# A change to a kernel

A Trainium2 kernel in raw Bass. Each change is traced through the code before it is run; then its result is given, and at the end why.

## The inputs

From the reference program:

~~~python
kernel_name = 'mk_metaformer_d1_conv_nhwc1024_r4_d81d26'
~~~

The reference program's inputs, by name, type and shape:

~~~text
x: float32 [1, 64, 32, 256]
L0_conv_pairs: float32 [1, 32, 32, 32]
L0_conv_ln_m_g: float32 [64]
L0_conv_ln_m_b: float32 [64]
L0_conv_ln_p_g: float32 [32]
L0_conv_ln_p_b: float32 [32]
L0_conv_Wq: float32 [64, 64]
L0_conv_Wk: float32 [64, 64]
L0_conv_Wv: float32 [64, 64]
L0_conv_Wg: float32 [64, 64]
L0_conv_bg: float32 [64]
L0_conv_Wb: float32 [32, 8]
L0_conv_Wo: float32 [64, 64]
L0_conv_bo: float32 [64]
L0_ffn_router_w: float32 [256, 8]
L0_ffn_router_b: float32 [8]
L0_ffn_gate_w: float32 [8, 256, 512]
L0_ffn_gate_b: float32 [8, 512]
L0_ffn_up_w: float32 [8, 256, 512]
L0_ffn_up_b: float32 [8, 512]
L0_ffn_down_w: float32 [8, 512, 256]
L0_ffn_down_b: float32 [8, 256]
~~~

## The kernel

This version passes the check below. Parts that the changes do not touch are left out, as marked.

~~~python
import concourse.bass as bass
from concourse import mybir
from contextlib import ExitStack
D_MODEL = 64
N_SEQ = 32
L_COL = 256
HEADS = 8
D_HEAD = D_MODEL // HEADS
P_DIM = 32
EXPERTS = 8
FF = 512
P = 128
N_HALF = N_SEQ // 2
QUADS = N_HALF // 4
L_HALF = L_COL // 2
GROUP = 4
CHUNK = 16
PAIR = 2 * CHUNK
PAIRS = L_COL // PAIR
TOK = CHUNK * N_SEQ
VCOL = D_HEAD + 1
Q_SCALE = float(D_HEAD) ** -0.5
TOKENS = D_MODEL * N_SEQ
TILES = TOKENS // P
TOP_K = 2
SLOTS = P
BLOCKS = (TOKENS * TOP_K + EXPERTS * (SLOTS - 1)) // SLOTS
BODY = (BLOCKS - 3) // 4
W_EXP = 2 * 2 * FF + (FF // P) * L_COL
W_PIECE = W_EXP // 3
ASSIGN = TILES * TOP_K
PIECES = 4
PIECE = ASSIGN // PIECES
EPS_COL = 1e-6
EPS_TOK = 1e-5
def build(nc, x, pairs, ln_m_g, ln_m_b, ln_p_g, ln_p_b, Wq, Wk, Wv, Wg, bg, Wb, Wo, bo,
          router_w, router_b, gate_w, gate_b, up_w, up_b, down_w, down_b, out):
    fp32, fp16, i32 = mybir.dt.float32, mybir.dt.float16, mybir.dt.int32
    ALU, ACT, AX = mybir.AluOpType, mybir.ActivationFunctionType, mybir.AxisListType
    ctx = ExitStack()
    with ctx:
        def sb(name, shape, dt=fp32):
            return ctx.enter_context(nc.sbuf_tensor(name, shape, dt))
        def sem(name):
            return ctx.enter_context(nc.semaphore(name))
# ... lines 46 to 66 left out
        bias_t = sb("bias_t", [64, 2 * P], fp16)
        pick = sb("pick", [64, P], fp16)
        head_mask = sb("head_mask", [P, GROUP])
        kb_head = sb("kb_head", [P, GROUP])
# ... lines 71 to 78 left out
        before = k_lo[:, 384:512]
        banks = ctx.enter_context(nc.psum_tensor("bank", [P, 8, 512], fp32))
        bank = [banks[:, i, :] for i in range(8)]
# ... lines 82 to 117 left out
        g_col, b_col, bo_col, bg_col, qb_col, kb_col, vb_col, gb_col = (small[:, 144 + i:145 + i] for i in range(8))
        v_tile = [v_t[:, i, :].rearrange("p (t h b c) -> p t h b c", t=8, h=HEADS, b=GROUP) for i in range(2)]
        N_TABLES = 11
        N_CONST, N_PAR, N_CENTER, N_ONES, N_PREP = 10, 18, 7, 2 + 2 * 4, 1 + 1 + 1 + 1 + 2
# ... lines 122 to 124 left out
        rw_sb = small[:, 192:208].rearrange("p (c e) -> p c e", c=2)
# ... lines 126 to 136 left out
        ws_flat = w_stage[:].rearrange("p k w -> p (k w)")
        def two(flat, at, size, dt=None, parts=None):
            out2 = []
            for i in range(2):
                t = flat[:, at + size * i:at + size * (i + 1)]
                t = t.bitcast(dt) if dt else t
                out2.append(t.rearrange("p (c t) -> p c t", c=parts) if parts else t)
            return out2
# ... lines 145 to 192 left out
        def steps(eng, signal):
            count = [0]
            def step(ins):
                ins.then_inc(signal, 1)
                count[0] += 1
                eng.wait_ge(signal, count[0])
                return count[0]
            return step
        names = """
            const_p const_v z_in0 z_in1 dve_step x_in0 x_in1 x_in2 x_in3 par_in pairs_in pair_par_in r_in
            w_in0 w_in1 w_in2 w_prep ones_ready pair_v pool_pair root_out table_loaded
            stats_ready mean_ready negm_ready xcol_dve xcol_act cen_ready sq_ready sum_ready pair_stats
            ztok_ready zhi_ready zlo_pool zlo_dve ztr_ready zst_act zst_dve
            pe_prep pe_bias vec_copied bias_copied
            q_ps k_ps v_ps g_ps s_ps av_ps at_ps wo_ps
            q_ready k_ready max_ready sub_ready exp_ready et_ready v_ready
            rden_ready norm_ready gate_ready gate_one gated_ready x1_ready w_hi_done w_hi_pool w_lo_done
            rw_ready rt_ps rt_sb logit_ps lt_ready lt_ps rs_ready xn_act xn_pool rows_out x1_out
            route_p sel_ready route_ps shift_ready prob_ready den_ready wfirst_ready w_ready
            block_ready values_pool place_ready tab_ps tables_ready bias_rows up_rows zero_ready pad_out
# ... lines 213 to 215 left out
        token_rows = nc.dram_tensor("token_rows", (TOKENS, L_COL), fp32, kind="Internal").ap()
# ... lines 217 to 219 left out
        def _(sp):
# ... lines 221 to 224 left out
            for h in range(2):
# ... lines 226 to 230 left out
                sp.dma_start(wo_half[rows, :], Wo).then_inc(s["par_in"], 16)
            sp.dma_start(rw_sb, router_w.rearrange("(c p) e -> p c e", p=P)).then_inc(s["r_in"], 16)
            sp.dma_start(rb_row, router_b.partition_broadcast(P)).then_inc(s["r_in"], 16)
            def load_weights(e):
                parts = (gate_w[e].rearrange("(c p) i -> p c i", p=P), up_w[e].rearrange("(c p) i -> p c i", p=P),
                         down_w[e].rearrange("(c p) l -> p c l", p=P))
                for k in range(3):
                    if e >= 1:
                        if k < 2:
                            sp.wait_ge(s["w_hi_done"], 2 * (e - 1) + k + 1)
                        sp.wait_ge(s["w_lo_done"], 3 * (e - 1) + k + 1)
                    c = 2 if k < 2 else 4
                    sp.dma_start(w_stage[:, k, :].rearrange("p (c i) -> p c i", c=c),
                                 parts[k]).then_inc(s[f"w_in{k}"], 16)
            def copy_tokens(j):
                if j == 4:
                    sp.wait_ge(s["zst_dve"], 1 + QUADS)
                if j >= 4:
                    sp.wait_ge(s["g_ps"], j - 1)
                sp.dma_start(z_pair[j % 2], z_flat[:, PAIR * N_SEQ * j:PAIR * N_SEQ * (j + 1)])\
                    .then_inc(s[f"z_in{j % 2}"], 16)
            load_weights(0)
            sp.wait_ge(s["zst_act"], QUADS - 1)
            sp.wait_ge(s["zst_dve"], 1)
            copy_tokens(2)
            copy_tokens(3)
# ... lines 257 to 296 left out
        def _(pool):
            const = steps(pool, s["const_p"])
            def eye(t):
                const(pool.memset(t, 0.0))
                const(pool.affine_select(out=t, in_=t, compare_op=ALU.not_equal, fill=1.0, base=0,
                                         pattern=[[-1, t.shape[1]]], channel_multiplier=1))
# ... lines 303 to 321 left out
            for t in v_tile:
                for u in range(4):
                    ones(pool.memset(t[32 * u:32 * u + 32, :, :, u, D_HEAD], 1.0))
            pool.wait_ge(s["pair_v"], 1)
            pair(pool.tensor_tensor(pr[0], pr[0], rstd_b, ALU.mult))
            def prepare_weights():
                pool.wait_ge(s["par_in"], 16 * N_PAR)
                prep(pool.tensor_scalar(w_fold, w_raw, g_col, None, ALU.mult))
            def split_weights():
                prep(pool.tensor_tensor(w_lo[0:64, :], w_fold[0:64, :], w_hi[0:64, :], ALU.subtract))
                for b in range(2):
                    rows = slice(64 * b, 64 * b + 64)
                    prep(pool.tensor_scalar(wo_half2[rows, b, :], wo_half[rows, :], 0.5, None, ALU.mult))
# ... lines 335 to 341 left out
            def gate_plus_one(j):
                pool.wait_ge(s["gate_ready"], j + 1)
                pool.tensor_scalar(gate[:, j % 2, :], gate[:, j % 2, :], 1.0, None, ALU.add).then_inc(s["gate_one"], 1)
            def weights_low(e, pieces):
                for k in pieces:
                    pool.wait_ge(s["w_hi_done"], 2 * e + k + 1)
                    hi = w_exp[:, bass.ds(e * 2 * W_EXP + k * W_PIECE, W_PIECE)]
                    lo = w_exp[:, bass.ds(e * 2 * W_EXP + W_EXP + k * W_PIECE, W_PIECE)]
                    pool.tensor_tensor(lo, w_stage[:, k, :], hi, ALU.subtract).then_inc(s["w_lo_done"], 1)
            def weights_split(e):
                k = 2
                pool.wait_ge(s[f"w_in{k}"], 16 * (e + 1))
                pool.tensor_copy(w_exp[:, bass.ds(e * 2 * W_EXP + k * W_PIECE, W_PIECE)], w_stage[:, k, :])\
                    .then_inc(s["w_hi_pool"], 1)
                pool.wait_ge(s["w_hi_pool"], e + 1)
                hi = w_exp[:, bass.ds(e * 2 * W_EXP + k * W_PIECE, W_PIECE)]
                lo = w_exp[:, bass.ds(e * 2 * W_EXP + W_EXP + k * W_PIECE, W_PIECE)]
                pool.tensor_tensor(lo, w_stage[:, k, :], hi, ALU.subtract).then_inc(s["w_lo_done"], 1)
            def pool_step(j):
                if j == 0:
                    gate_plus_one(0)
                weights_low(j, [0])
                if j + 1 < PAIRS:
                    gate_plus_one(j + 1)
                weights_low(j, [1])
                weights_split(j)
# ... lines 368 to 371 left out
            def table(ins):
                ins.then_inc(s["route_p"], 1)
                n_r[0] += 1
                pool.wait_ge(s["route_p"], n_r[0])
# ... lines 376 to 394 left out
            pool.wait_ge(s["prob_ready"], 1)
            pool.tensor_scalar(r_den, r_exp, 1.0, None, ALU.add).then_inc(s["den_ready"], 1)
            weight = steps(pool, s["w_ready"])
            pool.wait_ge(s["wfirst_ready"], 1)
# ... lines 399 to 402 left out
            for piece in range(PIECES):
                if piece == PIECES // 2:
                    pool.tensor_tensor(r_values[:, TILES:, 0:BLOCKS], r_block[:, TILES:, :],
                                       tid_f.unsqueeze(2).broadcast_to([P, TILES, BLOCKS]), ALU.mult)                        .then_inc(s["values_pool"], 1)
                cols = slice(PIECE * piece, PIECE * (piece + 1))
                for part, w in ((1, r_wh), (2, r_wl)):
# ... lines 409 to 415 left out
            def gather(b):
                if b >= 2:
                    pool.wait_ge(s["xt_ps"], b - 1)
                pool.indirect_dma_start(xg[b % 2], None, token_rows,
                                        bass.IndirectOffsetOnAxis(t_gather[:, b:b + 1], 0))\
                    .then_inc(s[f"x_got{b % 2}"], 16)
            def scatter(b):
                landed = [pool.value_load(t_landed[i][0:1, b:b + 1], min_val=16, max_val=8 * BLOCKS + 8)
                          for i in range(2)] if b >= 2 else []
                pool.wait_ge(s["y_ready"], b + 1)
                if b == 1:
                    pool.wait_ge(s["y_landed0"], 16)
                for i in range(len(landed)):
                    pool.wait_ge(s[f"y_landed{i}"], landed[i])
                pool.indirect_dma_start(out, bass.IndirectOffsetOnAxis(t_scatter[:, b:b + 1], 0), yw[b % 2], None,
                                        compute_op=ALU.add).then_inc(s[f"y_landed{b % 2}"], 16)
            for b in range(3):
                gather(b)
# ... lines 434 to 440 left out
        def _(pe):
            def keep_warm(count, free_bank=bank[7]):
                for _ in range(count):
                    pe.matmul(free_bank[:], ident_h[:], ones_h[:].unsqueeze(1).broadcast_to([P, 4, P]),
                              start=True, stop=True)
            def fold_vectors():
                pe.wait_ge(s["par_in"], 16 * N_PAR)
                for h in range(2):
                    for k in range(4):
                        pe.matmul(bank[7][64 * h:64 * h + 64, k:k + 1], w_raw[0:64, 64 * k:64 * k + 64],
                                  b_col[0:64, :], start=True, stop=True)
                pe.wait_ge(s["r_in"], 32)
                for c in range(2):
                    mm = pe.matmul(bank[7][:, 8:16], minus_mean, rw_sb[:, c, :], start=(c == 0), stop=(c == 1))
                mm.then_inc(s["pe_prep"], 1)
            def pair_bias():
                pe.wait_ge(s["pair_v"], 2)
                pe.wait_ge(s["pair_par_in"], 12 * 16)
                for i in range(N_SEQ):
                    rows = slice(32 * (i // 8), 32 * (i // 8) + 32)
                    out_v = bank[6][rows, 0:64].rearrange("p (h i) -> p h i", i=8)
                    mm = pe.matmul(out_v[:, :, i % 8], pr[1][rows, i % 8, :], wb_sb[rows, :], start=True, stop=True)
                mm.then_inc(s["pe_bias"], 1)
            def centre(k):
                h, q = stages[k]
                if k < QUADS:
                    pe.wait_ge(s["xcol_act"] if q == 1 else s["xcol_dve"], {0: 4, 2: 8, 1: 4, 3: 10}[q])
                    if q == 3:
                        pe.wait_ge(s["xcol_act"], 6)
                if k == QUADS + 2:
                    pe.wait_ge(s["bias_copied"], 8)
                if k == QUADS + 3:
                    pe.wait_ge(s["vec_copied"], 1)
                for i in range(4):
                    mm = pe.matmul(bank[k][:, P * i:P * i + P], x_col[q][i][:, L_HALF * h:L_HALF * h + L_HALF],
                                   center, start=True, stop=True)
                mm.then_inc(s["cen_ready"], 1)
            def stack_tokens(k):
                pe.wait_ge(s["zlo_dve"] if k % 2 else s["zlo_pool"], k // 2 + 1)
                if k >= QUADS:
                    pe.wait_ge(s["ztok_ready"], 2 * QUADS)
                if k >= QUADS + 2:
                    pe.wait_ge(s["zst_dve"], k - QUADS)
                dst = stacked[k].bitcast(fp16)
                for t in range(8):
                    mm = pe.transpose(dst[:, P * t:P * t + P], z_parts[k][:, t, :, :].rearrange("p s d -> p (s d)"),
                                      ident_h[:])
                mm.then_inc(s["ztr_ready"], 1)
            pe.wait_ge(s["const_p"], N_CONST)
            pe.wait_ge(s["const_v"], N_CENTER)
            pair_bias()
            fold_vectors()
            for k in range(2 * QUADS):
                centre(k)
            for k in range(QUADS):
                stack_tokens(k)
            def tokens_of(j, par):
                return z_flat[:, PAIR * N_SEQ * j:PAIR * N_SEQ * (j + 1)] if isinstance(j, int) else z_pair[par]
            def project(j, z, first=False):
                if first:
                    pe.wait_ge(s["w_prep"], N_PREP)
                    pe.wait_ge(s["zst_act"], QUADS - 1)
                    pe.wait_ge(s["zst_dve"], 1)
                else:
                    pe.wait_ge(s["v_ready"], GROUP * j)
                    pe.wait_ge(s["gate_ready"], j)
                for k, ready in ((0, "q_ps"), (1, "k_ps")):
                    for w, st in ((w_hi, True), (w_lo, False)):
                        for c in range(2):
                            mm = pe.matmul(bank[k if first else 4 + k][64 * c:64 * c + 64, :],
                                           w[:, 64 * k:64 * k + 64],
                                           z[:, TOK * c:TOK * c + TOK], start=st, stop=not st)
                    mm.then_inc(s[ready], 1)
            def values(j, z):
                pe.wait_ge(s["q_ready"], j + 1)
                for t in range(8):
                    for w, st in ((w_hi, True), (w_lo, False)):
                        mm = pe.matmul(bank[4][:, D_MODEL * t:D_MODEL * t + D_MODEL],
                                       z[:, P * t:P * t + P], w[:, 128:192], start=st, stop=not st)
                mm.then_inc(s["v_ps"], 1)
            def gates(j, z):
                pe.wait_ge(s["k_ready"], GROUP * (j + 1))
                for w, st in ((w_hi, True), (w_lo, False)):
                    for c in range(2):
                        mm = pe.matmul(bank[5][64 * c:64 * c + 64, :], w[:, 192:256],
                                       z[:, TOK * c:TOK * c + TOK]
                                       .rearrange("p (q u n) -> p u q n", q=4, u=4), start=st, stop=not st)
                mm.then_inc(s["g_ps"], 1)
            def scores(j, par, first=False):
                pe.wait_ge(s["k_ready"], GROUP * (j + 1))
                if not first:
                    pe.wait_ge(s["sub_ready"], 2 * j)
                for c in range(2):
                    for g in range(2):
                        pe.matmul(bank[2 * c + g], pick[:],
                                  bias_t[:, P * g:P * g + P].unsqueeze(1).broadcast_to([64, 4, P]),
                                  start=True, stop=False, skip_group_check=True)
                for q in range(4):
                    for u in range(4):
                        i = 4 * q + u
                        for c in range(2):
                            for g in range(2):
                                r0 = 64 * c + 32 * g
                                mm = pe.matmul(bank[2 * c + g][32 * u:32 * u + 32, P * q:P * q + P],
                                               q_sb[par][r0:r0 + 32, 32 * i:32 * i + 32],
                                               k_exp[r0:r0 + 32, :, 32 * i:32 * i + 32],
                                               start=False, stop=True, skip_group_check=True)
                mm.then_inc(s["s_ps"], 1)
            def attend(j, c, par, first=False):
                pe.wait_ge(s["et_ready"], 2 * j + c + 1)
                if c == 0:
                    pe.wait_ge(s["v_ready"], GROUP * (j + 1))
                if not (first and c == 0):
                    pe.wait_ge(s["norm_ready"], 2 * j + c)
                av = bank[6][:, 0:4 * HEADS * VCOL].rearrange("p (u h v) -> p u h v", u=4, h=HEADS)
                for h in range(HEADS):
                    for q in range(4):
                        mm = pe.matmul(av[32 * q:32 * q + 32, :, h, :],
                                       e_t[:, c, h // 4, P * q + 32 * (h % 4):P * q + 32 * (h % 4) + 32],
                                       v_tile[par][:, 4 * c + q, h, :, :], start=True, stop=True)
                mm.then_inc(s["av_ps"], 1)
            def turn_result(j):
                pe.wait_ge(s["norm_ready"], 2 * (j + 1))
                pe.wait_ge(s["x1_ready"], 1 + j)
                for u in range(4):
                    mm = pe.transpose(bank[7][:, P * u:P * u + P], att_n[:, u, :, :].rearrange("p c v -> p (c v)"),
                                      ident[:])
                mm.then_inc(s["at_ps"], 1)
            def project_out(j):
                pe.wait_ge(s["gated_ready"], j + 1)
                turned = att_t[:].rearrange("p (u q h n) -> p h q u n", u=4, q=4, h=2)
                for c in range(2):
                    for h in range(2):
                        mm = pe.matmul(bank[7][64 * h:64 * h + 64, 256 * c:256 * c + 256], wo_half2[:, c, :],
                                       turned[:, h], start=True, stop=True)
                mm.then_inc(s["wo_ps"], 1)
            def pe_step(j, par, first=False):
                z = tokens_of(j + 1, 1 - par)
                if not isinstance(j, int):
                    pe.wait_ge(s[f"z_in{1 - par}"], 8 * (j + 1) if par else 8 * j)
                project(j + 1, z)
                if not first:
                    turn_result(j - 1)
                values(j + 1, z)
                if not first:
                    project_out(j - 1)
                attend(j, 0, par, first=first)
                scores(j + 1, 1 - par)
                gates(j + 1, z)
                attend(j, 1, par)
            z = tokens_of(0, 0)
            project(0, z, first=True)
            pe.wait_ge(s["ztok_ready"], 2 * QUADS)
            values(0, z)
            for k in range(QUADS, 2 * QUADS):
                stack_tokens(k)
            scores(0, 0, first=True)
            gates(0, z)
            pe_step(0, 0, first=True)
            with pe.Fori(0, PAIRS // 2 - 1) as i:
                pe_step(2 * i + 1, 1)
                pe_step(2 * i + 2, 0)
            def router_tokens(c, k):
                if c == 1:
                    pe.wait_ge(s["rt_sb"], k + 1)
                for t in range(4):
                    mm = pe.transpose(bank[k][:, P * t:P * t + P], x_rows[:, 4 * k + t, P * c:P * c + P], ident[:])
                mm.then_inc(s["rt_ps"], 1)
            def router_logits(c, k):
                pe.wait_ge(s["rt_sb"], 4 * c + k + 1)
                mm = pe.matmul(bank[4][32 * k:32 * k + 32, :], rw_pad[:, c, :], x_t[c][k], start=(c == 0),
                               stop=(c == 1), skip_group_check=True)
                if c == 1 and k == 3:
                    mm.then_inc(s["logit_ps"], 1)
# ... lines 615 to 661 left out
            GU = [[bank[0], bank[1]], [bank[2], bank[3]]]
            XT, HT, YB = bank[4], bank[5], bank[6]
            expert_reg = [pe.alloc_register(f"pe_expert{i}") for i in range(2)]
            def load_expert(b, par):
                pe.reg_load(expert_reg[par], t_expert[0:1, bass.ds(b, 1)])
            def weights_of(par):
                return pe.snap(expert_reg[par], min_val=0, max_val=EXPERTS - 1) * (2 * W_EXP)
            def tokens_in(turn, par, first=False):
                b = 2 * turn + par
                pe.wait_ge(s[f"x_got{par}"], 16 * (turn + 1))
                if not first:
                    pe.wait_ge(s["xl_ready"], b)
                for c in range(2):
                    mm = pe.transpose(XT[:, P * c:P * c + P], xg[par][:, P * c:P * c + P], ident[:])
                mm.then_inc(s["xt_ps"], 1)
            def hidden(b, par, k, e, first=False):
                if k == 0:
                    pe.wait_ge(s["xl_ready"], b + 1)
                if not first:
                    pe.wait_ge(s["gadd_ready"] if k == 0 else s["uadd_ready"], b - 1)
                n = 0
                for xs, w in ((x_hi, 0), (x_hi, 1), (x_lo, 0)):
# ... lines 684 to 689 left out
            def hidden_turned(b, par, first=False):
                pe.wait_ge(s["h_ready"], b + 1)
                if not first:
                    pe.wait_ge(s["hl_ready"], b)
                for c in range(4):
                    mm = pe.transpose(HT[:, P * c:P * c + P], h_sb[par][:, P * c:P * c + P], ident[:])
                mm.then_inc(s["ht_ps"], 1)
# ... lines 697 to 741 left out
        def _(act):
# ... lines 743 to 745 left out
            for i in range(4):
                rows = slice(32 * i, 32 * i + 32)
                act.dma_start(pair_g[rows, :], ln_p_g.rearrange("(c a) -> c a", a=1)).then_inc(s["pair_par_in"], 16)
                act.dma_start(pair_b[rows, :], ln_p_b.rearrange("(c a) -> c a", a=1)).then_inc(s["pair_par_in"], 16)
                act.dma_start(wb_sb[rows, :], Wb).then_inc(s["pair_par_in"], 16)
            act.wait_ge(s["pair_stats"], 16)
            act.wait_ge(s["const_v"], N_CENTER)
# ... lines 753 to 756 left out
            for n in (4, 5, 6, 7, 14, 15):
                act.activation(x_col[n // 4][n % 4], x_rows[:, n, :], ACT.Identity, bias=neg_mean[:, n:n + 1],
                               scale=rs_col[:, n:n + 1]).then_inc(s["xcol_act"], 1)
            def squared(k):
                act.wait_ge(s["cen_ready"], k + 1)
                if k >= QUADS:
                    act.wait_ge(s["sum_ready"], k - QUADS + 1)
                act.activation(squares[k % QUADS], bank[k], ACT.Square, scale=1.0 / 8).then_inc(s["sq_ready"], 1)
            def token_roots(h):
                act.wait_ge(s["sum_ready"], QUADS * (h + 1))
                act.activation(sd_all[h], sum_tok[h], ACT.Sqrt, bias=eps_tok).then_inc(s["root_out"], 1)
            def high_parts(k):
                act.wait_ge(s["ztok_ready"], k + 1)
                act.activation(z_parts[k][:, :, 0, :], z_tok[k].rearrange("p (t d) -> p t d", t=8),
                               ACT.Copy).then_inc(s["zhi_ready"], 1)
            def stack_out(k):
                h, q = stages[k]
                act.wait_ge(s["ztr_ready"], k + 1)
                act.activation(z_stack_v[:, h, :, :, 4 * q:4 * q + 4],
                               stacked[k].bitcast(fp16).rearrange("p (i h l) -> p l h i", i=4, h=2),
                               ACT.Copy).then_inc(s["zst_act"], 1)
            for k in range(QUADS):
                squared(k)
            token_roots(0)
            for k in range(QUADS, 2 * QUADS):
                squared(k)
            for k in range(QUADS):
                high_parts(k)
            for k in range(QUADS - 1):
                stack_out(k)
            def values_out(j):
                act.wait_ge(s["v_ps"], j + 1)
                if j == 0:
                    act.wait_ge(s["ones_ready"], N_ONES)
                if j >= 2:
                    act.wait_ge(s["av_ps"], 2 * (j - 1))
                for u in range(GROUP):
                    rows = slice(32 * u, 32 * u + 32)
                    act.activation(v_tile[j % 2][rows, :, :, u, 0:D_HEAD],
                                   bank[4][rows, :].rearrange("p (t h c) -> p t h c", t=8, h=HEADS),
                                   ACT.Copy).then_inc(s["v_ready"], 1)
            def gate_tanh(j):
                act.wait_ge(s["g_ps"], j + 1)
                if j >= 2:
                    act.wait_ge(s["gated_ready"], j - 1)
                act.activation(gate[:, j % 2, :], bank[5], ACT.Tanh, bias=gb_col, scale=0.5)\
                    .then_inc(s["gate_ready"], 1)
            def queries_out(j):
                act.wait_ge(s["q_ps"], j + 1)
                if j >= 2:
                    act.wait_ge(s["s_ps"], j - 1)
                act.activation(q_sb[j % 2], bank[4 if j else 0], ACT.Identity, bias=qb_col, scale=Q_SCALE)\
                    .then_inc(s["q_ready"], 1)
            def keys_out(j):
                act.wait_ge(s["k_ps"], j + 1)
                if j >= 1:
                    act.wait_ge(s["s_ps"], j)
                for h in range(GROUP):
                    act.activation(k_exp[:, h, :], bank[5 if j else 1], ACT.Identity, bias=kb_head[:, h:h + 1],
                                   scale=head_mask[:, h:h + 1]).then_inc(s["k_ready"], 1)
            def exps(j, c):
                act.wait_ge(s["sub_ready"], 2 * j + c + 1)
                act.activation(s_exp[:, c, :, :], s_exp[:, c, :, :], ACT.Exp).then_inc(s["exp_ready"], 1)
            def weights_high(e, k):
                act.wait_ge(s[f"w_in{k}"], 16 * (e + 1))
                act.activation(w_exp[:, bass.ds(e * 2 * W_EXP + k * W_PIECE, W_PIECE)], w_stage[:, k, :],
                               ACT.Copy).then_inc(s["w_hi_done"], 1)
            def act_step(j):
                more = j + 1 < PAIRS
                if more:
                    queries_out(j + 1)
                exps(j, 0)
                if more:
                    keys_out(j + 1)
                exps(j, 1)
                weights_high(j, 0)
                if more:
                    values_out(j + 1)
                    gate_tanh(j + 1)
                weights_high(j, 1)
            token_roots(1)
            queries_out(0)
            keys_out(0)
            for k in range(QUADS, 2 * QUADS):
                high_parts(k)
            values_out(0)
            gate_tanh(0)
            for j in range(PAIRS):
                act_step(j)
            def tokens_out(c, k):
                act.wait_ge(s["rt_ps"], 4 * c + k + 1)
                act.activation(x_t[c][k], bank[k][:], ACT.Copy).then_inc(s["rt_sb"], 1)
            tokens_out(0, 0)
            tokens_out(0, 1)
            tokens_out(0, 2)
            tokens_out(0, 3)
            def normalised(n):
                act.activation(xn[:, n, :], x_rows[:, n, :], ACT.Identity, bias=neg_mean[:, n:n + 1],
                               scale=rs_col[:, n:n + 1]).then_inc(s["xn_act"], 1)
# ... lines 856 to 862 left out
            act.wait_ge(s["logit_ps"], 1)
            act.activation(logit_t, bank[4][:], ACT.Copy).then_inc(s["lt_ready"], 1)
            act.wait_ge(s["rs_ready"], 1)
            for n in range(TILES - 4):
# ... lines 867 to 870 left out
            def tokens_high(b, par, first=False):
                act.wait_ge(s["xt_ps"], b + 1)
                if not first:
                    act.wait_ge(s["gu_ps"], 2 * (b - 1))
                act.activation(x_hi[par], bank[4][:, 0:L_COL].rearrange("p (c t) -> p c t", c=2),
                               ACT.Copy).then_inc(s["xh_ready"], 1)
            def silu(b, par, first=False):
                act.wait_ge(s["gadd_ready"], b + 1)
                if not first:
                    act.wait_ge(s["h_ready"], b - 1)
                act.activation(g_silu[par], g_sum[par], ACT.Silu).then_inc(s["silu_ready"], 1)
            def hidden_high(b, par, first=False):
                act.wait_ge(s["ht_ps"], b + 1)
                act.activation(h_hi[par], bank[5][:].rearrange("p (c t) -> p c t", c=4),
                               ACT.Copy).then_inc(s["hh_ready"], 1)
            def weigh(b, par, first=False):
                act.wait_ge(s["yadd_ready"], b + 1)
                if b >= 2:
                    act.wait_ge(s[f"y_landed{b % 2}"], 16 * (b // 2))
                act.activation(yw[par], y_sum[par], ACT.Copy, scale=t_weight[:, bass.ds(b, 1)])\
                    .then_inc(s["y_ready"], 1)
            def act_block(b, par, first=False, more=2):
                hidden_high(b, par, first=first)
                if more >= 1:
                    silu(b + 1, 1 - par, first=first)
                if more >= 2:
                    tokens_high(b + 2, par)
                weigh(b, par, first=first)
# ... lines 899 to 907 left out
        def _(dve):
            step = steps(dve, s["dve_step"])
            n_v = [0]
            def const(ins):
                ins.then_inc(s["const_v"], 1)
                n_v[0] += 1
            def rsqrt(k, y, v, eps, sd, t, ready):
                dve.wait_ge(s["root_out"], k + 1)
                step(dve.reciprocal(y, sd))
                step(dve.scalar_tensor_tensor(out=t, in0=v, scalar=eps, in1=y, op0=ALU.add, op1=ALU.mult))
                step(dve.scalar_tensor_tensor(out=t, in0=t, scalar=-0.5, in1=y, op0=ALU.mult, op1=ALU.mult))
                last = dve.scalar_tensor_tensor(out=y, in0=t, scalar=1.5, in1=y, op0=ALU.add, op1=ALU.mult)
                if ready:
                    last.then_inc(ready, 1)
                else:
                    step(last)
# ... lines 924 to 945 left out
            def statistics(rows, done):
                for n in rows:
                    dve.bn_stats(bn[:, n, :], x_rows[:, n, :]).then_inc(s["stats_ready"], 1)
                dve.wait_ge(s["stats_ready"], done + len(rows))
                for n in rows:
                    dve.bn_aggr(mv[:, n, :], bn[:, n, :]).then_inc(s["mean_ready"], 1)
# ... lines 952 to 957 left out
            step(dve.transpose(pr[1].rearrange("p i c -> p (i c)"), pr[0].rearrange("p i c -> p (i c)")))
            dve.wait_ge(s["pair_par_in"], 12 * 16)
            dve.tensor_scalar(pr[1], pr[1], pair_g, pair_b, ALU.mult, ALU.add).then_inc(s["pair_v"], 1)
            rsqrt(1, rs_col, mv[:, :, 1], EPS_COL, sd_col, tmp_col, None)
            dve.scalar_tensor_tensor(out=neg_mean, in0=mv[:, :, 0], scalar=-1.0, in1=rs_col, op0=ALU.mult,
                                     op1=ALU.mult).then_inc(s["negm_ready"], 1)
            def columns(q, count=4):
                for i in range(count):
                    n = 4 * q + i
                    dve.tensor_scalar(x_col[q][i], x_rows[:, n, :], mv[:, n, 0:1], rs_col[:, n:n + 1],
                                      ALU.subtract, ALU.mult).then_inc(s["xcol_dve"], 1)
            columns(0)
            columns(2)
            columns(3, 2)
            dve.wait_ge(s["pe_bias"], 1)
            bias_v = [bias_t[32 * i:32 * i + 32, :].rearrange("p (h i) -> p h i", i=N_SEQ) for i in range(2)]
            for i in range(4):
                rows, cols = slice(32 * i, 32 * i + 32), slice(8 * i, 8 * i + 8)
                dve.tensor_copy(bias_v[0][:, :, cols], bank[6][rows, 0:64].rearrange("p (h i) -> p h i", i=8))\
                    .then_inc(s["bias_copied"], 1)
            dve.wait_ge(s["bias_copied"], 4)
            for i in range(4):
                rows, cols = slice(32 * i, 32 * i + 32), slice(8 * i, 8 * i + 8)
                dve.tensor_tensor(bias_v[1][:, :, cols], bank[6][rows, 0:64].rearrange("p (h i) -> p h i", i=8),
                                  bias_v[0][:, :, cols], ALU.subtract).then_inc(s["bias_copied"], 1)
            dve.wait_ge(s["pe_prep"], 1)
            step(dve.tensor_scalar(qb_col, bank[7][:, 0:1], Q_SCALE, None, ALU.mult))
            step(dve.tensor_copy(kb_col, bank[7][:, 1:2]))
            step(dve.tensor_scalar(kb_head[:], head_mask[:], kb_col, None, ALU.mult))
            step(dve.tensor_copy(vb_col, bank[7][:, 2:3]))
            step(dve.tensor_scalar(gb_col, bank[7][:, 3:4], bg_col, 0.5, ALU.add, ALU.mult))
            dve.tensor_tensor(rw_sb, rw_sb, bank[7][:, 8:16].unsqueeze(1).broadcast_to([P, 2, EXPERTS]),
                              ALU.add).then_inc(s["vec_copied"], 1)
            def token_sums(h):
                for k in range(QUADS * h, QUADS * (h + 1)):
                    dve.wait_ge(s["sq_ready"], k + 1)
                    dve.tensor_reduce(sum_tok[h][:, 8 * (k % QUADS):8 * (k % QUADS) + 8],
                                      squares[k % QUADS].rearrange("p (t d) -> p t d", t=8),
                                      AX.X, ALU.add).then_inc(s["sum_ready"], 1)
            def token_norms(h):
                dve.wait_ge(s["sum_ready"], QUADS * (h + 1))
                rsqrt(2 + h, rs_tok[h], sum_tok[h], EPS_TOK, sd_all[h], tmp_tok[h], None)
                for k in range(QUADS * h, QUADS * (h + 1)):
                    r = rs_tok[h][:, 8 * (k % QUADS):8 * (k % QUADS) + 8].unsqueeze(2).broadcast_to([P, 8, D_MODEL])
                    dve.tensor_tensor(z_tok[k].rearrange("p (t d) -> p t d", t=8),
                                      bank[k].rearrange("p (t d) -> p t d", t=8), r,
                                      ALU.mult).then_inc(s["ztok_ready"], 1)
            def low_part(k):
                dve.wait_ge(s["zhi_ready"], k + 1)
                dve.tensor_tensor(z_parts[k][:, :, 1, :], z_tok[k].rearrange("p (t d) -> p t d", t=8),
                                  z_parts[k][:, :, 0, :], ALU.subtract).then_inc(s["zlo_dve"], 1)
            def stack_out(k):
                h, q = stages[k]
                dve.wait_ge(s["ztr_ready"], k + 1)
                dve.tensor_copy(z_stack_v[:, h, :, :, 4 * q:4 * q + 4],
                                stacked[k].bitcast(fp16).rearrange("p (i h l) -> p l h i", i=4, h=2))\
                    .then_inc(s["zst_dve"], 1)
            token_sums(0)
            token_norms(0)
            low_part(1)
            low_part(3)
            token_sums(1)
            stack_out(3)
            token_norms(1)
            low_part(5)
            low_part(7)
            def row_maxes(j, c):
                dve.wait_ge(s["s_ps"], j + 1)
                dve.tensor_reduce(maxes[:, c, :], banks[:, 2 * c:2 * c + 2, :].rearrange("p g (a m) -> p (g a) m", m=N_SEQ),
                                  AX.X, ALU.max).then_inc(s["max_ready"], 1)
            def soften(j, c):
                dve.wait_ge(s["max_ready"], 2 * j + c + 1)
                if j >= 1:
                    dve.wait_ge(s["et_ready"], 2 * (j - 1) + c + 1)
                rows = "p g (a m) -> p (g a) m"
                dve.tensor_tensor(s_exp[:, c, :, :].rearrange(rows, m=N_SEQ),
                                  banks[:, 2 * c:2 * c + 2, :].rearrange(rows, m=N_SEQ),
                                  maxes[:, c, :].unsqueeze(2).broadcast_to([P, 2 * CHUNK, N_SEQ]),
                                  ALU.subtract).then_inc(s["sub_ready"], 1)
            def turn(j, c):
                dve.wait_ge(s["exp_ready"], 2 * j + c + 1)
                if j >= 1:
                    dve.wait_ge(s["av_ps"], 2 * (j - 1) + c + 1)
                dve.transpose(e_t[:, c, :, :].rearrange("p g t -> p (g t)"),
                              s_exp[:, c, :, :].rearrange("p g t -> p (g t)")).then_inc(s["et_ready"], 1)
            def normalise(j, c):
                dve.wait_ge(s["av_ps"], 2 * j + c + 1)
                av = bank[6][:, 0:4 * HEADS * VCOL].rearrange("p (u h v) -> p u h v", u=4, h=HEADS)
                rd = rden[:, c, :].rearrange("p (u h) -> p u h", u=4)
                dve.reciprocal(rd, av[:, :, :, D_HEAD]).then_inc(s["rden_ready"], 1)
                dve.wait_ge(s["rden_ready"], 2 * j + c + 1)
                if j >= 1:
                    dve.wait_ge(s["at_ps"], j)
                dve.tensor_tensor(att_n[:, :, c, :].rearrange("p u (h d) -> p u h d", h=HEADS), av[:, :, :, 0:D_HEAD],
                                  rd.unsqueeze(3).broadcast_to([P, 4, HEADS, D_HEAD]),
                                  ALU.mult).then_inc(s["norm_ready"], 1)
            def apply_gate(j):
                dve.wait_ge(s["at_ps"], j + 1)
                dve.wait_ge(s["gate_one"], j + 1)
                if j >= 1:
                    dve.wait_ge(s["wo_ps"], j)
                dve.scalar_tensor_tensor(out=att_t[:], in0=bank[7], scalar=vb_col, in1=gate[:, j % 2, :],
                                         op0=ALU.add, op1=ALU.mult).then_inc(s["gated_ready"], 1)
            def add_rows(j):
                dve.wait_ge(s["wo_ps"], j + 1)
                dst = x_rows[:, :, PAIR * j:PAIR * (j + 1)]
                dve.scalar_tensor_tensor(out=dst, in0=bank[7].rearrange("p (l n) -> p n l", l=PAIR),
                                         scalar=bo_col, in1=dst, op0=ALU.add, op1=ALU.add).then_inc(s["x1_ready"], 1)
            def dve_step(j):
                if j >= 1:
                    normalise(j - 1, 0)
                row_maxes(j, 0)
                soften(j, 0)
                if j >= 1:
                    normalise(j - 1, 1)
                row_maxes(j, 1)
                if j >= 1:
                    apply_gate(j - 1)
                turn(j, 0)
                soften(j, 1)
                if j >= 1:
                    add_rows(j - 1)
                turn(j, 1)
            for k in range(QUADS, 2 * QUADS):
                stack_out(k)
            dve.sem_inc(s["x1_ready"], 1)
            for j in range(PAIRS):
                dve_step(j)
            normalise(PAIRS - 1, 0)
            normalise(PAIRS - 1, 1)
            dve.memset(rw_pad, 0.0).then_inc(s["rw_ready"], 1)
            dve.wait_ge(s["rw_ready"], 1)
            dve.tensor_copy(rw_pad[:, :, 0:EXPERTS], rw_sb).then_inc(s["rw_ready"], 1)
            head, tail = slice(0, L_COL - 2 * PAIR), slice(L_COL - 2 * PAIR, L_COL)
            dve.wait_ge(s["x1_ready"], 1 + PAIRS - 2)
            for n in range(TILES // 2):
# ... lines 1094 to 1133 left out
            step(dve.tensor_tensor(r_sel.rearrange("p (e n) -> p n e", e=EXPERTS), r_top[:, 0], r_top[:, 1], ALU.add))
            dve.tensor_tensor_scan(r_incl, r_keep, r_sel, 0.0, ALU.mult, ALU.add).then_inc(s["sel_ready"], 1)
            dve.tensor_tensor(r_exp, r_m2, r_m1, ALU.subtract).then_inc(s["shift_ready"], 1)
            dve.wait_ge(s["route_ps"], 1)
# ... lines 1138 to 1194 left out
            def tokens_low(b, par, first=False):
                dve.wait_ge(s["xh_ready"], b + 1)
                dve.tensor_tensor(x_lo[par], bank[4][:, 0:L_COL].rearrange("p (c t) -> p c t", c=2), x_hi[par],
                                  ALU.subtract).then_inc(s["xl_ready"], 1)
            def expert_of(b):
                return dve.value_load(t_expert[0:1, bass.ds(b, 1)], min_val=0, max_val=EXPERTS - 1)
            def gate_bias(b, par, e, first=False):
                dve.wait_ge(s["gu_ps"], 2 * b + 1)
                if not first:
                    dve.wait_ge(s["silu_ready"], b - 1)
                dve.tensor_tensor(g_sum[par], bank[2 * par][:], gate_b_all[:, bass.ds(e * FF, FF)], ALU.add)\
                    .then_inc(s["gadd_ready"], 1)
            def up_bias(b, par, e, first=False):
                dve.wait_ge(s["gu_ps"], 2 * b + 2)
                dve.tensor_tensor(u_sum[par], bank[2 * par + 1][:], up_b_all[:, bass.ds(e * FF, FF)], ALU.add)\
                    .then_inc(s["uadd_ready"], 1)
            def gated(b, par, first=False):
                dve.wait_ge(s["silu_ready"], b + 1)
                dve.wait_ge(s["uadd_ready"], b + 1)
                if not first:
                    dve.wait_ge(s["ht_ps"], b - 1)
                dve.tensor_tensor(h_sb[par], g_silu[par], u_sum[par], ALU.mult).then_inc(s["h_ready"], 1)
            def hidden_low(b, par):
                dve.wait_ge(s["hh_ready"], b + 1)
                dve.tensor_tensor(h_lo[par], bank[5][:].rearrange("p (c t) -> p c t", c=4), h_hi[par],
                                  ALU.subtract).then_inc(s["hl_ready"], 1)
            def down_bias(b, par, e, first=False):
                dve.wait_ge(s["y_ps"], b + 1)
                dve.tensor_tensor(y_sum[par], bank[6][:, 0:L_COL], down_b_all[:, bass.ds(e * L_COL, L_COL)], ALU.add)\
                    .then_inc(s["yadd_ready"], 1)
            def dve_block(b, par, first=False, more=2):
                if more >= 1:
                    e1 = expert_of(b + 1)
                    gate_bias(b + 1, 1 - par, e1, first=first)
                hidden_low(b, par)
                if more >= 1:
                    up_bias(b + 1, 1 - par, e1)
                if more >= 2:
                    tokens_low(b + 2, par)
                if more >= 1:
                    gated(b + 1, 1 - par, first=first)
                down_bias(b, par, expert_of(b), first=first)
# ... lines 1237 to 1250 left out
_INS = ['x', 'L0_conv_pairs', 'L0_conv_ln_m_g', 'L0_conv_ln_m_b', 'L0_conv_ln_p_g', 'L0_conv_ln_p_b', 'L0_conv_Wq',
# ... lines 1252 to 1254 left out
def kernel(**inputs):
# ... lines 1256 to 1261 left out
    for name in _INS:
        a = _np.ascontiguousarray(inputs[name])
        arrays[f"in_{name}_dram"] = a
        args.append(nc.dram_tensor(f"in_{name}_dram", a.shape, _mybir.dt.from_np(a.dtype), kind="ExternalInput").ap())
    args.append(nc.dram_tensor("out_dram", (TOKENS + SLOTS, L_COL), _mybir.dt.float32, kind="ExternalOutput").ap())
# ... lines 1267 to 1270 left out
~~~

## The check

Each version is built for the chip and then run in the instruction-level simulator with its race detector on. The run must end, and the outputs must be finite and agree with the reference within bounds. A version can fail by a data race, a semaphore race, a deadlock, NaN or inf, wrong values, a read of memory that it has not written, or a refusal by the build. The simulator fills memory that was never written with NaN and refuses most reads of bytes that still belong to an earlier tile.

## Change 1, to the kernel above

~~~diff
--- before.py
+++ after.py
@@ -203,7 +203,7 @@
             w_in0 w_in1 w_in2 w_prep ones_ready pair_v pool_pair root_out table_loaded
             stats_ready mean_ready negm_ready xcol_dve xcol_act cen_ready sq_ready sum_ready pair_stats
             ztok_ready zhi_ready zlo_pool zlo_dve ztr_ready zst_act zst_dve
-            pe_prep pe_bias vec_copied bias_copied
+            pe_prep pe_bias vec_copied bias_high bias_copied
             q_ps k_ps v_ps g_ps s_ps av_ps at_ps wo_ps
             q_ready k_ready max_ready sub_ready exp_ready et_ready v_ready
             rden_ready norm_ready gate_ready gate_one gated_ready x1_ready w_hi_done w_hi_pool w_lo_done
@@ -244,7 +244,8 @@
                                  parts[k]).then_inc(s[f"w_in{k}"], 16)
             def copy_tokens(j):
                 if j == 4:
-                    sp.wait_ge(s["zst_dve"], 1 + QUADS)
+                    sp.wait_ge(s["zst_dve"], 3)
+                    sp.wait_ge(s["zst_act"], QUADS + 1)
                 if j >= 4:
                     sp.wait_ge(s["g_ps"], j - 1)
                 sp.dma_start(z_pair[j % 2], z_flat[:, PAIR * N_SEQ * j:PAIR * N_SEQ * (j + 1)])\
@@ -455,7 +456,6 @@
                 mm.then_inc(s["pe_prep"], 1)
             def pair_bias():
                 pe.wait_ge(s["pair_v"], 2)
-                pe.wait_ge(s["pair_par_in"], 12 * 16)
                 for i in range(N_SEQ):
                     rows = slice(32 * (i // 8), 32 * (i // 8) + 32)
                     out_v = bank[6][rows, 0:64].rearrange("p (h i) -> p h i", i=8)
@@ -468,7 +468,7 @@
                     if q == 3:
                         pe.wait_ge(s["xcol_act"], 6)
                 if k == QUADS + 2:
-                    pe.wait_ge(s["bias_copied"], 8)
+                    pe.wait_ge(s["bias_copied"], 4)
                 if k == QUADS + 3:
                     pe.wait_ge(s["vec_copied"], 1)
                 for i in range(4):
@@ -479,8 +479,10 @@
                 pe.wait_ge(s["zlo_dve"] if k % 2 else s["zlo_pool"], k // 2 + 1)
                 if k >= QUADS:
                     pe.wait_ge(s["ztok_ready"], 2 * QUADS)
-                if k >= QUADS + 2:
-                    pe.wait_ge(s["zst_dve"], k - QUADS)
+                if k == QUADS + 2:
+                    pe.wait_ge(s["zst_dve"], 2)
+                if k == QUADS + 3:
+                    pe.wait_ge(s["zst_act"], QUADS)
                 dst = stacked[k].bitcast(fp16)
                 for t in range(8):
                     mm = pe.transpose(dst[:, P * t:P * t + P], z_parts[k][:, t, :, :].rearrange("p s d -> p (s d)"),
@@ -488,12 +490,17 @@
                 mm.then_inc(s["ztr_ready"], 1)
             pe.wait_ge(s["const_p"], N_CONST)
             pe.wait_ge(s["const_v"], N_CENTER)
+            pe.wait_ge(s["pair_v"], 1)
+            keep_warm(12)
             pair_bias()
+            for k in range(QUADS):
+                centre(k)
             fold_vectors()
-            for k in range(2 * QUADS):
+            for k in range(QUADS, 2 * QUADS - 1):
                 centre(k)
             for k in range(QUADS):
                 stack_tokens(k)
+            centre(2 * QUADS - 1)
             def tokens_of(j, par):
                 return z_flat[:, PAIR * N_SEQ * j:PAIR * N_SEQ * (j + 1)] if isinstance(j, int) else z_pair[par]
             def project(j, z, first=False):
@@ -528,7 +535,9 @@
                 mm.then_inc(s["g_ps"], 1)
             def scores(j, par, first=False):
                 pe.wait_ge(s["k_ready"], GROUP * (j + 1))
-                if not first:
+                if first:
+                    pe.wait_ge(s["bias_copied"], 8)
+                else:
                     pe.wait_ge(s["sub_ready"], 2 * j)
                 for c in range(2):
                     for g in range(2):
@@ -590,12 +599,14 @@
                 attend(j, 1, par)
             z = tokens_of(0, 0)
             project(0, z, first=True)
+            keep_warm(12, bank[3])
+            scores(0, 0, first=True)
             pe.wait_ge(s["ztok_ready"], 2 * QUADS)
             values(0, z)
+            gates(0, z)
             for k in range(QUADS, 2 * QUADS):
                 stack_tokens(k)
-            scores(0, 0, first=True)
-            gates(0, z)
+            pe.wait_ge(s["zst_act"], QUADS + 1)
             pe_step(0, 0, first=True)
             with pe.Fori(0, PAIRS // 2 - 1) as i:
                 pe_step(2 * i + 1, 1)
@@ -775,10 +786,18 @@
                 act.activation(z_stack_v[:, h, :, :, 4 * q:4 * q + 4],
                                stacked[k].bitcast(fp16).rearrange("p (i h l) -> p l h i", i=4, h=2),
                                ACT.Copy).then_inc(s["zst_act"], 1)
+            def bias_high():
+                act.wait_ge(s["pe_bias"], 1)
+                bias_v = bias_t[0:32, :].rearrange("p (h i) -> p h i", i=N_SEQ)
+                for i in range(4):
+                    rows, cols = slice(32 * i, 32 * i + 32), slice(8 * i, 8 * i + 8)
+                    act.activation(bias_v[:, :, cols], bank[6][rows, 0:64].rearrange("p (h i) -> p h i", i=8),
+                                   ACT.Copy).then_inc(s["bias_high"], 1)
+            bias_high()
             for k in range(QUADS):
                 squared(k)
             token_roots(0)
-            for k in range(QUADS, 2 * QUADS):
+            for k in range(QUADS, 2 * QUADS - 1):
                 squared(k)
             for k in range(QUADS):
                 high_parts(k)
@@ -803,6 +822,8 @@
                     .then_inc(s["gate_ready"], 1)
             def queries_out(j):
                 act.wait_ge(s["q_ps"], j + 1)
+                if j == 0:
+                    act.wait_ge(s["vec_copied"], 1)
                 if j >= 2:
                     act.wait_ge(s["s_ps"], j - 1)
                 act.activation(q_sb[j % 2], bank[4 if j else 0], ACT.Identity, bias=qb_col, scale=Q_SCALE)\
@@ -834,13 +855,16 @@
                     values_out(j + 1)
                     gate_tanh(j + 1)
                 weights_high(j, 1)
-            token_roots(1)
+            squared(2 * QUADS - 1)
             queries_out(0)
             keys_out(0)
+            token_roots(1)
             for k in range(QUADS, 2 * QUADS):
                 high_parts(k)
             values_out(0)
             gate_tanh(0)
+            stack_out(QUADS + 1)
+            stack_out(QUADS + 3)
             for j in range(PAIRS):
                 act_step(j)
             def tokens_out(c, k):
@@ -969,25 +993,12 @@
             columns(0)
             columns(2)
             columns(3, 2)
-            dve.wait_ge(s["pe_bias"], 1)
             bias_v = [bias_t[32 * i:32 * i + 32, :].rearrange("p (h i) -> p h i", i=N_SEQ) for i in range(2)]
-            for i in range(4):
-                rows, cols = slice(32 * i, 32 * i + 32), slice(8 * i, 8 * i + 8)
-                dve.tensor_copy(bias_v[0][:, :, cols], bank[6][rows, 0:64].rearrange("p (h i) -> p h i", i=8))\
-                    .then_inc(s["bias_copied"], 1)
-            dve.wait_ge(s["bias_copied"], 4)
+            dve.wait_ge(s["bias_high"], 4)
             for i in range(4):
                 rows, cols = slice(32 * i, 32 * i + 32), slice(8 * i, 8 * i + 8)
                 dve.tensor_tensor(bias_v[1][:, :, cols], bank[6][rows, 0:64].rearrange("p (h i) -> p h i", i=8),
                                   bias_v[0][:, :, cols], ALU.subtract).then_inc(s["bias_copied"], 1)
-            dve.wait_ge(s["pe_prep"], 1)
-            step(dve.tensor_scalar(qb_col, bank[7][:, 0:1], Q_SCALE, None, ALU.mult))
-            step(dve.tensor_copy(kb_col, bank[7][:, 1:2]))
-            step(dve.tensor_scalar(kb_head[:], head_mask[:], kb_col, None, ALU.mult))
-            step(dve.tensor_copy(vb_col, bank[7][:, 2:3]))
-            step(dve.tensor_scalar(gb_col, bank[7][:, 3:4], bg_col, 0.5, ALU.add, ALU.mult))
-            dve.tensor_tensor(rw_sb, rw_sb, bank[7][:, 8:16].unsqueeze(1).broadcast_to([P, 2, EXPERTS]),
-                              ALU.add).then_inc(s["vec_copied"], 1)
             def token_sums(h):
                 for k in range(QUADS * h, QUADS * (h + 1)):
                     dve.wait_ge(s["sq_ready"], k + 1)
@@ -1012,12 +1023,22 @@
                 dve.tensor_copy(z_stack_v[:, h, :, :, 4 * q:4 * q + 4],
                                 stacked[k].bitcast(fp16).rearrange("p (i h l) -> p l h i", i=4, h=2))\
                     .then_inc(s["zst_dve"], 1)
+            def copy_vectors():
+                dve.wait_ge(s["pe_prep"], 1)
+                step(dve.tensor_scalar(qb_col, bank[7][:, 0:1], Q_SCALE, None, ALU.mult))
+                step(dve.tensor_copy(kb_col, bank[7][:, 1:2]))
+                step(dve.tensor_scalar(kb_head[:], head_mask[:], kb_col, None, ALU.mult))
+                step(dve.tensor_copy(vb_col, bank[7][:, 2:3]))
+                step(dve.tensor_scalar(gb_col, bank[7][:, 3:4], bg_col, 0.5, ALU.add, ALU.mult))
+                dve.tensor_tensor(rw_sb, rw_sb, bank[7][:, 8:16].unsqueeze(1).broadcast_to([P, 2, EXPERTS]),
+                                  ALU.add).then_inc(s["vec_copied"], 1)
             token_sums(0)
             token_norms(0)
             low_part(1)
             low_part(3)
+            copy_vectors()
+            stack_out(3)
             token_sums(1)
-            stack_out(3)
             token_norms(1)
             low_part(5)
             low_part(7)
@@ -1078,8 +1099,8 @@
                 if j >= 1:
                     add_rows(j - 1)
                 turn(j, 1)
-            for k in range(QUADS, 2 * QUADS):
-                stack_out(k)
+            stack_out(QUADS)
+            stack_out(QUADS + 2)
             dve.sem_inc(s["x1_ready"], 1)
             for j in range(PAIRS):
                 dve_step(j)
~~~

### Trace

1. Hunks, in the diff's order.
- Names: adds semaphore `bias_high`.
- SP `copy_tokens(4)`: `zst_dve` 5 becomes `zst_dve` 3 plus `zst_act` 5.
- PE `pair_bias`: drops the `pair_par_in` wait.
- PE `centre(6)`: `bias_copied` 8 becomes 4.
- PE `stack_tokens`: k=6 waits `zst_dve` 2, k=7 waits `zst_act` 4.
- PE start: `pair_v` 1, `keep_warm(12)` on bank 7, `centre(0..3)` before `fold_vectors`, `centre(7)` after `stack_tokens(0..3)`.
- PE `scores(first)`: adds `bias_copied` 8.
- PE order after `project(0)`: warm matmuls on bank 3, scores, values, gates, `stack_tokens(4..7)`, then `zst_act` 5.
- ACT: `bias_high()` reads bank 6 and writes `bias_t[0:32]`; `squared(7)` moves later; `queries_out(0)` waits `vec_copied`; `token_roots(1)` moves; `stack_out(5)` and `stack_out(7)` are new on ACT.
- DVE: the four high bias copies go, the vector copies move into `copy_vectors`, `stack_out(3)` moves ahead of `token_sums(1)`, and only `stack_out(4)` and `stack_out(6)` remain of the last four.

2. Is `wb_sb` still loaded when `pair_bias` reads it? PE waits `pair_v` 2. The second increment is on DVE's `dve.tensor_scalar(pr[1], pr[1], pair_g, pair_b, ...)`, which follows `dve.wait_ge(s["pair_par_in"], 12 * 16)`. The full count of all twelve loads therefore precedes it. The first increment, which Pool's `wait_ge(pair_v, 1)` meets, is in left-out lines. The chain closes the dropped wait.

3. Are the early warm matmuls legal? They read `ident_h` and `ones_h` and write all 512 columns of bank 7. The writer of `ones_h` is in left-out lines, so nothing is claimed about it beyond the `const_p`, `const_v` and `pair_v` waits in front. `fold_vectors` later rewrites its bank 7 columns on the same PE; the Trainium skill's PSUM page says matmuls start and complete in program order. Each fold group starts with `start=True`, so old bits there do no harm.

4. Bias path. ACT waits `pe_bias` 1, and its output is fp16 SBUF from PSUM partitions 32*i to 32*i+31, shape [32, 8, 8], a legal Copy. It increments `bias_high` four times. DVE waits `bias_high` 4, then reads bank 6 and `bias_v[0]`. The two engines never read bank 6 together. DVE's four subtractions each increment `bias_copied`: 1, 2, 3, 4. `centre(6)` overwrites bank 6 after `bias_copied` 4, which stands behind both readers. This part is ordered.

5. How far can `bias_copied` count? The removed block held `dve.tensor_copy(bias_v[0]...).then_inc(s["bias_copied"], 1)` four times, and the retained block holds the subtraction four times. The old total was 4+4 = 8, matching the old wait in `centre(6)`. The new total is 4; the other four increments go to `bias_high`, a different semaphore. Still, `scores(0, 0, first=True)` now executes `pe.wait_ge(s["bias_copied"], 8)`. No printed line adds another increment, no loop repeats the subtraction, and the old total already accounted exactly for 8. This wait remains at 4 < 8.

6. Does PE reach that wait, or does it stall earlier? `centre(0..3)` need `xcol_dve` 4, 8, 10 and `xcol_act` 4, 6: `columns(0)`, `columns(2)`, `columns(3, 2)` give ten on DVE, and ACT gives six before `bias_high`. `fold_vectors` needs only the loads. `centre(4)`, `centre(5)` have no wait, and `centre(6)` is met at 4. ACT runs `squared(0..3)`, `token_roots(0)`, `squared(4..6)` with `sum_ready` 1..3, then `high_parts(0..3)` with `ztok_ready` 4.

7. DVE runs `token_norms(0)` with `root_out` 3, then `low_part(1)`, `low_part(3)`, then `copy_vectors` with `pe_prep` 1 already given by the fold. `stack_out(3)` waits `ztr_ready` 4, given by `stack_tokens(0..3)`. `centre(7)` waits `vec_copied` 1, given before that. No cycle arises, and bank 7 is rewritten only after DVE has copied the vectors from it.

8. ACT then does `stack_out(0..2)`, so `zst_act` is 3, and `squared(7)` with `cen_ready` 8 and `sum_ready` 4. PE `project(0)` needs `zst_act` 3 and `zst_dve` 1, both available; the remaining `w_prep` producers are partly left out and no printed hunk changes them. `queries_out(0)` and `keys_out(0)` follow with `vec_copied` met, giving `k_ready` 4. PE passes the bank 3 warm matmuls and the first wait of `scores`, then stops on `bias_copied` 8.

9. Who could free it? DVE proceeds to `token_sums(1)`, `token_norms(1)`, `low_part(5)`, `low_part(7)`, and then `stack_out(4)`, which waits `ztr_ready` 5. That comes from `stack_tokens(4)`, which sits behind the stalled scores on PE. ACT goes on to `values_out(0)`, waiting `v_ps` 1, also behind the stall. Neither engine increments `bias_copied` while stopped, nor would later printed code do so.

10. Remaining stack counts. The DVE order would be `stack_out(3)`=1, `(4)`=2, `(6)`=3; the ACT order would be 0, 1, 2 =3, `(5)`=4, `(7)`=5. Thus k=6 waiting `zst_dve` 2 follows readout 4, and k=7 waiting `zst_act` 4 follows readout 5, the same two readouts that the old waits named. SP's pair 3 and 5 covers all four second-half readouts, and PE's `zst_act` 5 plus the later chain would be reachable. The banks behind `stacked` are left out, so their map is not relied on. These counts are consistent.

11. Weighing. The early order of banks 6 and 7 and of the moved vectors holds on the printed lines. `ones_h` in the early warm matmuls stays an unseen point with no evidence of a fault. The certain fault is a count: a wait for 8 on a semaphore that the printed code can raise only to 4. It is met on every schedule, in the first scores, before any of the later reordering runs. The forecast is a hang with PE, ACT and DVE stopped.

Verdict before the run: it deadlocks (chance of passing: 3 in 100).

### Result

The version deadlocked.

~~~text
DeadlockException: Deadlock detected!
simulate(): machine quiescent with 54 timeline(s) still parked — deadlock:
  core 0 I-1605: parked on SemWait { wait: SyncWait { sync_type: semaphore, id: 142, ant_name: Some("bias_copied"), wait_mode: sem_ge_imm, wait_value: Some(8), wait_reg: None }, receive_overhead_ns: 29 }
  core 0 I-258: parked on SemWait { wait: SyncWait { sync_type: semaphore, id: 160, ant_name: Some("gate_ready"), wait_mode: sem_ge_imm, wait_value: Some(1), wait_reg: None }, receive_overhead_ns: 35 }
[cut]
~~~

## Trying a fix

Step 5 found it: the message parks I-1605 on `bias_copied` at `wait_value: Some(8)`, against the 4 increments counted there. The parked `gate_ready` 1 fits Pool's `gate_plus_one(0)`, downstream. The rest is cut. The first `scores` must wait for 4, which also covers the `bias_high` copies.

~~~diff
--- before.py
+++ after.py
@@ -537,5 +537,5 @@
                 pe.wait_ge(s["k_ready"], GROUP * (j + 1))
                 if first:
-                    pe.wait_ge(s["bias_copied"], 8)
+                    pe.wait_ge(s["bias_copied"], 4)
                 else:
                     pe.wait_ge(s["sub_ready"], 2 * j)
~~~

Count 4 is reached by the four subtractions, which follow `bias_high` 4, so both halves of `bias_t` are written before `scores` reads them. `centre(6)` already passed the same count. The remaining waits look reachable on the printed lines. The new risk is a fault that the hang hid: banks behind `stacked`, or SBUF views shared with `q_sb`, `k_exp` and `z_parts` in left-out lines, under the changed order. A pass is likely. Chance of passing: 85 in 100.

The patched version passed the check.

The run confirms the count of 4 and shows no other fault behind the hang; the patched version was not run on a chip. The patch cures the fault and gives up no overlap or part of the change. The cause's "must wait for 4" is too strong: `centre(6)` comes earlier on PE with `pe.wait_ge(s["bias_copied"], 4)`, so the wait in `scores` could also be dropped. The link to Pool is offered only as a fit.

## Why change 1 failed

A wait for at least a count is met only if the increments already made and those that can still come add up to that count. Before the change, DVE's four `tensor_copy` and four subtractions all incremented `bias_copied`, and the only printed wait for 8 stood in `centre(6)`. A chip would be harmed as well: the Trainium skill's page on debugging hangs lists unsatisfiable semaphore waits as a cause of kernel hangs.

The trace in hindsight. Step 5 decided it, and steps 6 to 9 showed that PE reaches the wait and that nothing later can free it. Step 3 left the writer of `ones_h` open, step 8 some `w_prep` producers and step 10 the bank map of `stacked`. The patched version keeps all of that code, so the check found no fault there; a chip run was not made.

To carry over. When a change moves some of a semaphore's increments to a new semaphore, recount the total that remains and compare it with every wait on the old one, including waits that the same change adds.
